# A change to a kernel

A Trainium2 kernel in raw Bass. Each change is traced through the code before it is run; then its result is given, and at the end why.

## The inputs

From the reference program:

~~~python
kernel_name = 'mk_hybrid_d1_jaxref_r8_4b864a'
~~~

The reference program's inputs, by name, type and shape:

~~~text
L0_attn_a_hidden_states: float32 [32, 256, 128]
L0_attn_a_Wq: float32 [128, 128]
L0_attn_a_bq: float32 [128]
L0_attn_a_Wk: float32 [128, 128]
L0_attn_a_bk: float32 [128]
L0_attn_a_Wv: float32 [128, 128]
L0_attn_a_bv: float32 [128]
L0_attn_a_rel_bias: float32 [32, 16]
L0_attn_b_qkv_proj: float32 [384, 128]
L0_attn_b_qkv_bias: float32 [384]
L0_attn_b_out_proj: float32 [128, 128]
L0_attn_b_out_bias: float32 [128]
L0_ffn_sg: float32 [352, 128]
L0_ffn_su: float32 [352, 128]
L0_ffn_sd: float32 [128, 352]
L0_ffn_rg: float32 [7, 352, 128]
L0_ffn_ru: float32 [7, 352, 128]
L0_ffn_rd: float32 [7, 128, 352]
L0_ffn_wr: float32 [7, 128]
L0_ffn_rb: float32 [7]
~~~

## The kernel

This version passes the check below. Parts that the changes do not touch are left out, as marked.

~~~python
import numpy as np
import concourse.bass as bass
from concourse import mybir
F32 = mybir.dt.float32
F32R = mybir.dt.float32r
BF16 = mybir.dt.bfloat16
I32 = mybir.dt.int32
U32 = mybir.dt.uint32
ALU = mybir.AluOpType
ACT = mybir.ActivationFunctionType
AX = mybir.AxisListType
P = 128
BATCH, SEQ, D = 32, 256, 128
HEADS, DH = 16, 8
BUCKETS = 32
ROUTED, INNER = 7, 352
CHUNK = 512
TOK = CHUNK // P
TOKENS = BATCH * SEQ
PASSES = TOKENS // CHUNK
GROUPS = HEADS // 4
UNITS = 2 * HEADS
EPS = 1e-5
MAGIC = float(0x5F3759DF)
# ... lines 25 to 31 stand in the diff
Z_RING, PT_RING, NM_RING = 4, 8, 8
DVE_COPIES = (3, 11, 19, 27)
BLOCK = CHUNK
# ... lines 35 to 41 stand in the diff
HIGH_Q, HIGH_K = (0, 1), (0, 2)
C_ID, C_IOTA = 0, P
C_RANK = C_IOTA + 8
C_IDS = C_RANK + 8
C_TAIL = C_IDS + 2 * 2 * TOK
C_HEAD = C_TAIL + TOK
C_KEPT = C_BEFORE = C_HEAD + 4
C_HOT = C_BEFORE + P
# ... lines 50 to 56 stand in the diff
    c[:, C_ID:C_ID + P] = np.eye(P)
    c[:, C_IOTA:C_IOTA + 8] = np.arange(8)
    c[:, C_RANK:C_RANK + 8] = REGION * np.arange(8)
# ... lines 60 to 79 left out
def block_constants():
    c = np.zeros((1, B_ALL), np.float32)
    e = np.arange(8)
    c[0, B_STEP:B_STEP + 16] = BLOCK * np.arange(16)
    c[0, B_UPTO:B_UPTO + 64] = (e[None, :] <= e[:, None]).reshape(-1)
# ... lines 85 to 90 stand in the diff
        self.kind, self.i = kind, i
        self.g = i if kind == "A" else i + PASSES
        self.first = isinstance(i, int) and i == 0
    def count(self, per, n):
        per = per if isinstance(per, dict) else {"A": per, "B": per}
        before = 0 if self.kind == "A" else PASSES * per["A"]
        return self.i * per[self.kind] + (CREDIT + before + n)
    def before(self, per, n=0):
        return self.count(per, -n)
class Block:
# ... lines 101 to 107 stand in the diff
        self.last = isinstance(i, int) and self.number == BLOCKS - 1
    def next(self):
        return Block(self.kind, self.i, self.k + 1)
    def previous(self):
# ... lines 112 to 120 stand in the diff
    "spread": {"sync": 4.0}, "vcopy": {"pool": 0.5},
    "keep": {"pool": 0.7}, "scores": {"pe": 0.45, "dve": 1.0, "act": 1.0}, "probs": {"pe": 0.6, "act": 0.6, "dve": 0.7},
    "mix": {"pe": 1.0, "dve": 0.45}, "context": {"pe": 0.3, "dve": 0.6, "pool": 0.4},
    "bscores": {"pe": 1.0, "dve": 1.4, "act": 0.65}, "bprobs": {"dve": 0.72}, "bmix": {"pe": 1.7, "dve": 0.6},
    "bturn": {"pe": 0.6, "act": 0.6}, "bout": {"pe": 1.25, "dve": 0.7},
    "begin": {"pool": 0.7}, "stats2": {"dve": 1.8}, "newton2": {"pool": 4.0}, "xn2": {"dve": 1.5}, "rows": {"pool": 1.2},
# ... lines 127 to 132 left out
FLOW = ("pe", "act", "dve", "pool", "sync")
# ... lines 134 to 261 left out
    last = UNITS + (LEAD["A"] if lead else 0)
# ... lines 263 to 287 left out
    return eng in WORK[step]
def order(kind, experts, units, head):
    left = {e: [] for e in FLOW}
    needs, tail = {}, {}
# ... lines 292 to 308 left out
    done, free, out = {}, {e: 0.0 for e in FLOW}, {e: [] for e in FLOW}
# ... lines 310 to 333 left out
def run_passes(engine, name, kind, experts, units, head, before=lambda: None, after=lambda: None):
    def run(steps, this, following, ahead):
        before()
        for group, step, n in steps[name]:
            if group == 0:
                experts(this, step, n)
            elif group == 2:
                head(ahead, step, n)
            elif step in ("scores", "probs") and n >= UNITS:
                units(ahead, step, n - UNITS)
            else:
                units(following, step, n)
        after()
# ... lines 347 to 352 left out
def spread(ap, axis, n):
    ap = ap.unsqueeze(axis)
    shape = list(ap.shape)
    shape[axis] = n
    return ap.broadcast_to(shape)
def program(nc, x, w_qk, b_qk, w_vvo, b_rows, rel, w_shared, w_routed, wd, wr, const, bconst, out):
    def sb(name, shape, dt=F32):
        return nc.alloc_sbuf_tensor(name, shape, dt)
    cst = sb("cst", [P, C_KEPT])
    ident = cst[:, C_ID:C_ID + P]
    bcst = sb("bcst", [1, B_ALL])
    before = sb("before", [P, P], BF16)
# ... lines 365 to 399 left out
    h1F = sb("h1F", [P, TOK, D])
    xo = sb("xo", [P, TOK, D])
    xs = sb("xs", [P, 2, TOK, ROW])
# ... lines 403 to 423 left out
    index = sb("index", [P, 2, TOK], I32)
# ... lines 425 to 428 left out
    needed = sb("needed", [1, 8])
    upto = sb("upto", [1, 8, 8])
    ends = sb("ends", [1, 8])
# ... lines 432 to 448 stand in the diff
    flip = probT[:, 1, 0:P]
    before_raw = probT[:, 1, P:2 * P]
    ws_raw = probT[:, 2:4, 0:INNER]
    BANKS = ("S0", "S1", "T0", "T1", "O", "E0", "E1", "Y")
    bank = {n: nc.alloc_psum_tensor(f"bank_{n}", [P, 512], F32) for n in BANKS}
# ... lines 454 to 457 left out
    x2 = nc.dram_tensor("x2", [TOKENS + BLOCK, D], F32).ap()
    regions = nc.dram_tensor("regions", [ROUTED * REGION + BLOCK, ROW], F32).ap()
    w_parts = nc.dram_tensor("w_parts", [2 * ROUTED, P, 2 * INNER], F32).ap()
    sem = nc.alloc_semaphore
    setup_landed, weights_landed = sem("setup_landed"), sem("weights_landed")
    trev_stored, bias_landed = sem("trev_stored"), sem("bias_landed")
    flipped, bias_ready = sem("flipped"), sem("bias_ready")
    setup_dve, setup_pe, setup_pool, spare_rows = sem("setup_dve"), sem("setup_pe"), sem("setup_pool"), sem("spare_rows")
    ws_landed, ws_cut = sem("ws_landed"), sem("ws_cut")
    raw_landed, part_ready, part_stored = sem("raw_landed"), sem("part_ready"), sem("part_stored")
    x_landed, moments1, rstd1, normed1 = sem("x_landed"), sem("moments1"), sem("rstd1"), sem("normed1")
    turned1, xnT_ready, qk_done, qk_high, qk_out = sem("turned1"), sem("xnT_ready"), sem("qk_done"), sem("qk_high"), sem("qk_out")
    v_done, v_out, v_copied = sem("v_done"), sem("v_out"), sem("v_copied")
    spread_landed = [sem(f"spread_landed_{g}") for g in range(GROUPS)]
    kept, scored, biased, exp_done = sem("kept"), sem("scored"), sem("biased"), sem("exp_done")
    transposed, copied_act, copied_dve = sem("transposed"), sem("copied_act"), sem("copied_dve")
    mixed, oT_ready, context_turned, context_out, h1_part = (
        sem("mixed"), sem("oT_ready"), sem("context_turned"), sem("context_out"), sem("h1_part"))
    b_scored, b_biased, b_exp, b_turned = sem("b_scored"), sem("b_biased"), sem("b_exp"), sem("b_turned")
    b_mixed, b_context, ctx_turned, ctxT_ready, b_outed, h1_done = (
        sem("b_mixed"), sem("b_context"), sem("ctx_turned"), sem("ctxT_ready"), sem("b_outed"), sem("h1_done"))
    h1F_ready, moments2, rstd2, normed2 = sem("h1F_ready"), sem("moments2"), sem("rstd2"), sem("normed2")
    rows_ready, turned2, xf_ready, xh_ready, xl_ready = (
        sem("rows_ready"), sem("turned2"), sem("xf_ready"), sem("xh_ready"), sem("xl_ready"))
    logits_done, lg_ready, gap_ready, e2_ready = sem("logits_done"), sem("lg_ready"), sem("gap_ready"), sem("e2_ready")
    marked, ranked, placed, indexed, tallied, scattered = (
        sem("marked"), sem("ranked"), sem("placed"), sem("indexed"), sem("tallied"), sem("scattered"))
    gate_done, th_ready, a_ready, up_done, h_ready = (
        sem("gate_done"), sem("th_ready"), sem("a_ready"), sem("up_done"), sem("h_ready"))
    down_done, summed, ended, xo_ready, stored = sem("down_done"), sem("summed"), sem("ended"), sem("xo_ready"), sem("stored")
# ... lines 488 to 498 stand in the diff
    CONTEXTS = A_ONLY(2 * GROUPS)
    BY_ACT = A_ONLY(UNITS - len(DVE_COPIES))
    BY_DVE = A_ONLY(len(DVE_COPIES))
    passed = {}
    def alone(eng):
        if eng not in passed:
            passed[eng] = sem(f"passed_{len(passed)}")
        eng.sem_inc(passed[eng], 1)
    def landed(p):
        return (p.i + 1) * 16 if p.kind == "A" else (p.i + 1) * 64 + 16 * PASSES
    def scattered_before(p):
        return CLEARED + p.g * (16 * 2 * TOK)
# ... lines 511 to 514 left out
    def wait_copy(eng, p, n):
        back = [m for m in range(UNITS) if copier(m) == copier(n)]
        upto = sum(m <= n for m in back) if n >= 0 else sum(m <= n + UNITS for m in back) - len(back)
# ... lines 518 to 521 left out
    def copy_probs(eng, copy, done, p, n):
        eng.wait_ge(transposed, p.count(A_ONLY(UNITS), n + 1))
        eng.wait_ge(mixed, p.count(CONTEXTS, (n - PT_RING) // 4 + 1))
        copy(probT[:, n % PT_RING, :], bank[f"T{n % 2}"][:, :]).then_inc(done, 1)
# ... lines 526 to 534 stand in the diff
    with nc.Block() as block:
        @block.sync
        def _(sp):
            sp.sem_inc(stored, 16)
# ... lines 539 to 546 left out
            sp.dma_start(bcst[:, :], bconst).then_inc(setup_landed, 16)
            def load(p):
                sp.wait_ge(normed1, p.before(1))
                sp.wait_ge(kept, p.before(1))
                if p.kind == "A":
                    src = x[bass.ds(p.i * CHUNK, CHUNK), :].rearrange("(t p) d -> p t d", p=P)
# ... lines 553 to 559 stand in the diff
                if step == "load" and not (p.kind == "A" and p.first):
                    load(p)
                elif step == "spread":
# ... lines 563 to 566 left out
                    for c in range(4):
                        for m, (dst, high) in enumerate(((qx, HIGH_Q), (kx, HIGH_K))):
                            src = (qk_hi if c in high else qk_lo)[32 * n:32 * n + 32, m, :]
                            sp.dma_start(dst[c:P:4, n, :].bitcast(F32), src.bitcast(F32)).then_inc(spread_landed[n], 16)
            def experts(p, step, n):
                if step == "raw":
                    sp.wait_ge(part_ready, p.count(A_ONLY(2), 0))
                    sp.dma_start(raw[:, :], w_routed[bass.ds(p.i, 1), :, :].rearrange("a p c -> (a p) c")
                                 ).then_inc(raw_landed, 16)
                elif step == "lay":
                    sp.wait_ge(part_ready, p.count(A_ONLY(2), 2))
                    sp.dma_start(w_parts[bass.ds(p.i, 1), :, :].rearrange("a p c -> (a p) c"),
# ... lines 579 to 586 left out
            sp.dma_start(bc[:, 0:width], bass.AP(b_rows.tensor, b_rows.offset, [[0, P], [1, width]])
                         ).then_inc(weights_landed, 16)
            sp.dma_start(router[:, 0:7], wr).then_inc(weights_landed, 16)
            sp.dma_start(wds[:, :, :], wd[ROUTED]).then_inc(weights_landed, 16)
# ... lines 591 to 594 left out
            skewed = bass.AP(trev_dram.tensor, trev_dram.offset, [[1, P], [512, HEADS], [1, 3 * P]])
            sp.dma_start(bias_a, skewed).then_inc(bias_landed, 16)
            for kind in "AB":
                run_passes(sp, "sync", kind, experts, units, head)
                layer = "AB".index(kind)
                sp.wait_ge(table_ready, layer + 1)
                sp.wait_ge(scattered, CLEARED + (layer + 1) * PASSES * 16 * 2 * TOK)
                sp.wait_ge(part_stored, 16 + 16 * 2 * ROUTED)
                for e in range(ROUTED):
                    at_row = sp.value_load(tails[0:1, e:e + 1], min_val=0, max_val=ROUTED * REGION - BLOCK)
# ... lines 605 to 627 stand in the diff
            for s in (kept, rstd1, rstd2, v_copied, h1_part, h1F_ready, rows_ready, xh_ready, xl_ready, part_ready):
                pool.sem_inc(s, CREDIT)
            steps = [0]
# ... lines 631 to 635 left out
            def then(instruction):
                mark_step(instruction)
                settle()
# ... lines 639 to 642 left out
            def rstd(k, done):
                v, yy, a, b = (rs[:, k, m, :] for m in range(4))
                then(pool.tensor_scalar(v, moments[:, k, :, 1], EPS, None, ALU.add))
                then(pool.tensor_scalar(yy.bitcast(I32), v.bitcast(I32), -0.5, MAGIC, ALU.mult, ALU.add))
                for m in range(NEWTON):
                    then(pool.tensor_tensor(a, yy, yy, ALU.mult))
                    then(pool.tensor_tensor(b, a, v, ALU.mult))
                    then(pool.tensor_scalar(a, b, -0.5, 1.5, ALU.mult, ALU.add))
                    last = pool.tensor_tensor(yy, yy, a, ALU.mult)
                    if m < NEWTON - 1:
                        then(last)
                last.then_inc(done, 1)
            def head(p, step, n):
                if step == "newton1":
                    pool.wait_ge(moments1, p.count(1, 1))
                    pool.wait_ge(normed1, p.before(1))
                    alone(pool)
# ... lines 660 to 675 left out
            def units(p, step, n):
                if step == "keep":
                    pool.wait_ge(x_landed, landed(p))
# ... lines 679 to 685 left out
                elif step == "context":
# ... lines 687 to 691 left out
                    pool.tensor_tensor(dst, dst, ctxt[:, n % 2, :, :], ALU.add).then_inc(h1_part, 1)
            def experts(p, step, n):
# ... lines 694 to 706 left out
                elif step == "rows":
# ... lines 708 to 712 left out
                    pool.tensor_scalar(ids[:, :, :], ids[:, :, :], float(CHUNK if p.kind == "A" else 4 * TOK), None, ALU.add
                                       ).then_inc(rows_ready, 1)
                elif step == "cut2":
                    if n == 0:
                        pool.wait_ge(xf_ready, p.count(1, 1))
                        pool.wait_ge(up_done, p.before(NT))
                        alone(pool)
                        pool.tensor_copy(xh[:, :], xf[:, :]).then_inc(xh_ready, 1)
                    else:
                        pool.wait_ge(xh_ready, p.count(1, 1))
                        alone(pool)
                        pool.tensor_tensor(xl[:, :], xf[:, :], xh[:, :].bitcast(F32), ALU.subtract).then_inc(xl_ready, 1)
                elif step == "scatter":
                    k, t = n // TOK, n % TOK
                    if n == 0:
# ... lines 728 to 730 left out
                        alone(pool)
                    pool.indirect_dma_start(
                        out=regions[:, :], out_offset=bass.IndirectOffsetOnAxis(ap=index[:, k, t:t + 1], axis=0),
                        in_=xs[:, k, t, :], in_offset=None).then_inc(scattered, 16)
                elif step == "part":
                    if n == 0:
                        pool.wait_ge(raw_landed, p.i * 16 + 16)
                        pool.wait_ge(part_stored, p.i * 16 + 16)
                        alone(pool)
                        pool.tensor_copy(part[:, 0, :], raw[:, :]).then_inc(part_ready, 1)
                    else:
                        pool.wait_ge(part_ready, p.count(A_ONLY(2), 1))
                        alone(pool)
                        pool.tensor_tensor(part[:, 1, :], raw[:, :], part[:, 0, :].bitcast(F32), ALU.subtract
# ... lines 745 to 774 stand in the diff
            pool.tensor_tensor(ws[:, :, 1, :], ws_raw, ws[:, :, 0, :].bitcast(F32), ALU.subtract).then_inc(ws_cut, 1)
            pool.wait_ge(weights_landed, 6 * 16)
            for kind in "AB":
                layer = "AB".index(kind)
# ... lines 779 to 784 stand in the diff
        def _(act):
            for s in (exp_done, copied_act, xnT_ready, qk_high, b_exp, ctxT_ready, xf_ready, e2_ready, th_ready, summed,
                      xbh_ready, b_th, y_ready):
                act.sem_inc(s, CREDIT)
            def head(p, step, n):
                half = "AB".index(p.kind)
                if step == "turn1":
                    act.wait_ge(turned1, p.count(1, 1))
                    act.wait_ge(v_done, p.before(1))
                    act.activation(xnT[:, :], bank["E0"][:, :], ACT.Copy).then_inc(xnT_ready, 1)
                elif step == "qk" and p.kind == "A":
# ... lines 796 to 799 left out
                    act.activation(qk_hi[:, n, :], bank[("E1", "E0")[n]][:, :], ACT.Identity, bias=bcol[:, half, n:n + 1]
                                   ).then_inc(qk_high, 1)
                elif step == "qk":
                    act.wait_ge(qk_done, p.count(2, n + 1))
                    act.wait_ge(b_scored, p.before(B_ONLY(GROUPS)))
                    if n == 0:
                        act.activation(qb[:, :], bank["E1"][:, :], ACT.Identity, bias=bcol[:, half, 0:1]).then_inc(qk_out, 1)
                    else:
                        for h in range(4):
                            src = bank["E0"][:, :].rearrange("p (t j m) -> p t j m", t=TOK, j=4)
# ... lines 810 to 828 left out
            def experts(p, step, n):
# ... lines 830 to 837 left out
                elif step == "gate":
                    lo, hi = TILES[n]
                    act.wait_ge(gate_done, p.count(NT, n + 1))
                    act.wait_ge(h_ready, p.count(NT, n - 1))
                    act.activation(th[0:hi - lo, n % 2, :], bank["E0"][0:hi - lo, :], ACT.Tanh, scale=0.5).then_inc(th_ready, 1)
# ... lines 843 to 854 left out
            def gate_of(b, n):
                lo, hi = TILES[n]
# ... lines 857 to 859 left out
                act.activation(th[0:hi - lo, k % 2, :], pair(k)[0][0:hi - lo, :], ACT.Tanh, scale=0.5).then_inc(b_th, 1)
            def high_of(b):
                act.wait_ge(x_turned, b.count(1, 1))
                act.wait_ge(b_up, b.count(NT, -NT))
                act.activation(xbh[b.k % 2][:, :], bank["E0"][:, :], ACT.Copy).then_inc(xbh_ready, 1)
            def sum_of(b):
                act.wait_ge(b_down, b.count(NT, NT))
                act.wait_ge(y_turned, b.count(1, 0))
                act.activation(y[:, :], bank["Y"][:, :], ACT.Copy).then_inc(y_ready, 1)
# ... lines 869 to 890 left out
        def _(dve):
# ... lines 892 to 898 left out
            dve.memset(tail[:, :, :], 0.0).then_inc(setup_dve, 1)
# ... lines 900 to 904 left out
            for half in range(2):
                dve.tensor_scalar(bcol[:, half, 0:1], bcol[:, half, 0:1], SCALE, None, ALU.mult).then_inc(setup_dve, 1)
                dve.tensor_scalar(proj[:, half, 0, :], proj[:, half, 0, :], SCALE, None, ALU.mult).then_inc(setup_dve, 1)
            dve.tensor_scalar(kcol[:, :], cst[:, C_HEAD:C_HEAD + 4], bcol[:, 1, 1:2], None, ALU.mult).then_inc(setup_dve, 1)
# ... lines 909 to 915 left out
            def then(instruction):
                mark_step(instruction)
                settle()
# ... lines 919 to 922 left out
            def moments_of(source, k, done):
# ... lines 924 to 928 left out
                last.then_inc(done, 1)
            def normalise(source, dst, k, done):
# ... lines 931 to 933 left out
                last.then_inc(done, 1)
            def head(p, step, n):
                if step == "stats1":
                    dve.wait_ge(x_landed, landed(p))
# ... lines 938 to 943 left out
                elif step == "qk":
# ... lines 945 to 950 left out
                    dve.scalar_tensor_tensor(out=qk_lo[:, n, :], in0=bank[("E1", "E0")[n]][:, :], scalar=bcol[:, half, n:n + 1],
                                             in1=qk_hi[:, n, :].bitcast(F32), op0=ALU.add, op1=ALU.subtract).then_inc(qk_out, 1)
                elif step == "v":
# ... lines 954 to 956 left out
                    dve.tensor_tensor(vnew[:, :, :], bank["E1"][:, :].rearrange("p (t d) -> p t d", t=TOK),
                                      spread(bc[:, m * P:(m + 1) * P], 1, TOK), ALU.add).then_inc(v_out, 1)
            def units(p, step, n):
# ... lines 960 to 977 left out
                elif step == "context":
# ... lines 979 to 982 left out
                    dve.tensor_tensor(ctxt[:, n % 2, :, :].rearrange("p t (j d) -> p (t j) d", d=DH), o[:, :, 0:DH],
                                      spread(rec[:, 0:8], 2, DH), ALU.mult).then_inc(context_out, 1)
                elif step == "bscores":
# ... lines 986 to 989 left out
                    dve.tensor_tensor(z[:, n, :].rearrange("p (h m) -> p h m", m=32), sc,
                                      spread(maxb[:, n, :], 2, 32), ALU.subtract).then_inc(b_biased, 1)
# ... lines 992 to 995 left out
                elif step == "bmix":
# ... lines 997 to 1000 left out
                    dve.tensor_tensor(ctxb[:, n, :].rearrange("p (h d) -> p h d", d=DH), o[:, :, 0:DH],
                                      spread(rec[:, :], 2, DH), ALU.mult).then_inc(b_context, 1)
                elif step == "bout":
# ... lines 1004 to 1006 left out
                    dve.tensor_tensor(h1[:, :, :], h1[:, :, :], o, ALU.add).then_inc(h1_done, 1)
            def route(p, n):
# ... lines 1009 to 1025 left out
                else:
                    dve.wait_ge(ranked, p.before(1))
                    dve.tensor_tensor(mark[:, :, :], hot2[:, 0, :, :], hot2[:, 1, :, :], ALU.add).then_inc(marked, 1)
            def experts(p, step, n):
# ... lines 1030 to 1045 left out
                elif step == "share":
# ... lines 1047 to 1056 left out
                    else:
# ... lines 1058 to 1060 left out
                        dve.tensor_scalar(xs[:, :, :, D], share[:, 1:3, :], 0.5, None, ALU.mult).then_inc(weighed, 1)
                elif step == "rank":
                    if n == 0:
                        dve.wait_ge(ranked, p.count(1, 1))
                        dve.tensor_tensor(place[:, :, :], bank["Y"][:, 0:8 * TOK].rearrange("p (t e) -> p t e", t=TOK),
                                          spread(cst[:, C_RANK:C_RANK + 8], 1, TOK), ALU.add).then_inc(placed, 1)
# ... lines 1067 to 1079 left out
                    else:
                        settle()
                        dve.tensor_tensor(so_far[:, :], so_far[:, :], in_pass[:, :], ALU.add).then_inc(tallied, 1)
                elif step == "gate":
                    lo, hi = TILES[n]
                    dve.wait_ge(th_ready, p.count(NT, n + 1))
                    a = th[0:hi - lo, n % 2, :]
                    dve.scalar_tensor_tensor(out=a, in0=a, scalar=1.0, in1=bank["E0"][0:hi - lo, :], op0=ALU.add,
                                             op1=ALU.mult).then_inc(a_ready, 1)
                elif step == "up":
                    lo, hi = TILES[n]
# ... lines 1091 to 1093 left out
                    dve.tensor_tensor(hid[0:hi - lo, n, :], th[0:hi - lo, n % 2, :], bank["E1"][0:hi - lo, :], ALU.mult
                                      ).then_inc(h_ready, 1)
                elif step == "end":
# ... lines 1097 to 1099 left out
                    dve.tensor_tensor(xo[:, :, :], bank["Y"][:, :].rearrange("p (t d) -> p t d", t=TOK), h1F[:, :, :], ALU.add
                                      ).then_inc(xo_ready, 1)
            def make_table(layer):
                dve.wait_ge(counted, layer + 1)
                count_afresh()
                then(dve.tensor_copy(found[:, :], bank["Y"][0:1, 0:8]))
                then(dve.tensor_tensor(steps16[:, :, :], spread(found[:, :], 2, 16), spread(bcst[:, B_STEP:B_STEP + 16], 1, 8),
                                       ALU.is_gt))
                then(dve.tensor_reduce(needed[:, :], steps16[:, :, :], AX.X, ALU.add))
                then(dve.tensor_tensor(upto[:, :, :], spread(needed[:, :], 1, 8),
                                       bcst[:, B_UPTO:B_UPTO + 64].rearrange("p (a b) -> p a b", a=8), ALU.mult))
                then(dve.tensor_reduce(ends[:, :], upto[:, :, :], AX.X, ALU.add))
                then(dve.tensor_tensor(past[:, :, :], spread(bcst[:, B_NUMBER:B_NUMBER + BLOCKS], 2, ROUTED),
# ... lines 1113 to 1125 stand in the diff
                dve.tensor_tensor(tails[:, :], found[:, :], bcst[:, B_BASE:B_BASE + 8], ALU.add).then_inc(table_ready, 1)
            def low_of(b):
                dve.wait_ge(xbh_ready, b.count(1, 1))
                dve.wait_ge(b_up, b.count(NT, -NT))
                dve.tensor_tensor(xbl[b.k % 2][:, :], bank["E0"][:, :], xbh[b.k % 2][:, :].bitcast(F32), ALU.subtract
                                  ).then_inc(xbl_ready, 1)
            def tile_of(b, n):
                lo, hi = TILES[n]
                k = NT * b.k + n
                gate, up = pair(k)
                a = th[0:hi - lo, k % 2, :]
                dve.wait_ge(b_th, b.count(NT, n + 1))
                dve.scalar_tensor_tensor(out=a, in0=a, scalar=1.0, in1=gate[0:hi - lo, :], op0=ALU.add, op1=ALU.mult
                                         ).then_inc(b_a, 1)
                dve.wait_ge(b_a, b.count(NT, n + 1))
                dve.wait_ge(b_up, b.count(NT, n + 1))
                dve.wait_ge(b_down, b.count(NT, n + 1 - NT))
# ... lines 1143 to 1151 stand in the diff
                tile_of(b, 0)
                if not b.last:
                    low_of(b.next())
                tile_of(b, 1)
                if not b.opens:
# ... lines 1157 to 1165 left out
        def _(pe):
            for s in (turned1, qk_done, v_done, scored, transposed, mixed, context_turned, b_scored, b_mixed, ctx_turned,
                      b_outed, turned2, logits_done, ranked, gate_done, up_done, down_done, ended, x_turned, b_gate, b_up,
                      b_down, y_turned):
# ... lines 1170 to 1173 left out
            pe.wait_ge(setup_pool, 2)
# ... lines 1175 to 1182 left out
            def turn(name, source, done):
                for t in range(TOK):
                    last = pe.transpose(bank[name][:, t * P:(t + 1) * P], source[:, t, 0:D], ident)
                last.then_inc(done, 1)
# ... lines 1187 to 1210 left out
            def units(p, step, n):
                if step == "scores":
# ... lines 1213 to 1218 left out
                    for t in range(2):
                        lo = b * SEQ + t * P
# ... lines 1221 to 1290 left out
            def experts(p, step, n):
# ... lines 1292 to 1302 left out
                elif step == "rank":
# ... lines 1304 to 1306 left out
                    last = pe.matmul(bank["Y"][:, 0:8 * TOK], ones[:, :], spread(so_far[:, :], 1, TOK), start=False, stop=False)
                    for t in range(TOK - 1):
                        last = pe.matmul(bank["Y"][:, 8 * (t + 1):8 * TOK], ones[:, :], spread(mark[:, t, :], 1, TOK - 1 - t),
                                         start=False, stop=(t == TOK - 2))
                    last.then_inc(ranked, 1)
                elif step == "gate":
                    lo, hi = TILES[n]
# ... lines 1314 to 1318 left out
                    product(bank["E0"][0:hi - lo, :], ws[:, 0, :, :], lo, hi, xh[:, :], xl[:, :]).then_inc(gate_done, 1)
                elif step == "up":
                    lo, hi = TILES[n]
# ... lines 1322 to 1326 left out
                    product(bank["E1"][0:hi - lo, :], ws[:, 1, :, :], lo, hi, xh[:, :], xl[:, :]).then_inc(up_done, 1)
                elif step == "down":
                    pe.wait_ge(h_ready, p.count(NT, NT))
                    pe.wait_ge(placed, p.count(1, 1))
                    for m, (lo, hi) in enumerate(TILES):
                        last = pe.matmul(bank["Y"][:, :], wds[0:hi - lo, m, :], hid[0:hi - lo, m, :], start=(m == 0),
                                         stop=(m == NT - 1))
                    last.then_inc(down_done, 1)
                elif step == "end":
                    pe.wait_ge(summed, p.count(1, 1))
                    for t in range(TOK):
# ... lines 1338 to 1351 stand in the diff
                x_hi, x_lo = xbh[b.k % 2][:, :], xbl[b.k % 2][:, :]
                product(gate[0:hi - lo, :], w[:, 0, :, :], lo, hi, x_hi, x_lo).then_inc(b_gate, 1)
                pe.wait_ge(b_h, b.count(NT, n - 1))
                product(up[0:hi - lo, :], w[:, 1, :, :], lo, hi, x_hi, x_lo).then_inc(b_up, 1)
            def down(b, n):
                lo, hi = TILES[n]
                pe.wait_ge(b_h, b.count(NT, n + 1))
                if n == 0:
                    pe.wait_ge(y_ready, b.count(1, 0))
                pe.matmul(bank["Y"][:, :], wdb[b.k % RING][0:hi - lo, n, :], hid[0:hi - lo, n, :], start=(n == 0),
                          stop=(n == NT - 1)).then_inc(b_down, 1)
            def turn_out(b):
                pe.wait_ge(y_ready, b.count(1, 1))
                pe.wait_ge(y_out, b.count(1, 0))
                for t in range(TOK):
                    last = pe.transpose(bank["E1"][:, t * P:(t + 1) * P], y[:, t * P:(t + 1) * P], ident)
                last.then_inc(y_turned, 1)
            def block_of(b):
                if b.opens:
                    turn_in(b)
                gate_and_up(b, 0)
                if not b.last:
                    turn_in(b.next())
                if not b.opens:
                    down(b.previous(), 2)
                gate_and_up(b, 1)
                if not b.opens:
# ... lines 1379 to 1385 left out
            for kind in "AB":
                layer = "AB".index(kind)
                run_passes(pe, "pe", kind, experts, units, head)
                pe.wait_ge(tallied, CREDIT + PASSES * (layer + 1))
                pe.wait_ge(xo_ready, CREDIT + PASSES * (layer + 1))
# ... lines 1391 to 1421 left out
~~~

## The check

Each version is built for the chip and then run in the instruction-level simulator with its race detector on. The run must end, and the outputs must be finite and agree with the reference within bounds. A version can fail by a data race, a semaphore race, a deadlock, NaN or inf, wrong values, a read of memory that it has not written, or a refusal by the build. The simulator fills memory that was never written with NaN and refuses most reads of bytes that still belong to an earlier tile.

## Change 1, to the kernel above

~~~diff
--- before.py
+++ after.py
@@ -25,7 +25,7 @@
 NEWTON = 3
 FAR = 3.0e38
 CREDIT = 8
-ADDED, CLEARED = 128, 64
+ADDED, CLEARED = 32, 64
 TILES = ((0, P), (P, 2 * P), (2 * P, INNER))
 NT = len(TILES)
 LEAD = {"A": 4, "B": 0}
@@ -35,7 +35,7 @@
 REGION = TOKENS + BLOCK
 BLOCKS = 2 * TOKENS // BLOCK + ROUTED - 1
 ROW = D + 2
-ROUND, RING = 6, 3
+ROUND, RING, ROW_RING, Y_RING = 6, 3, 6, 3
 VW = DH + 1
 SLOTS = 7
 SCALE = float(DH) ** -0.5
@@ -50,7 +50,8 @@
 C_FLIP = C_HOT + 512
 C_ALL = C_FLIP + P
 B_STEP, B_UPTO, B_NUMBER, B_ROWS, B_BASE = 0, 16, 80, 80 + BLOCKS, 80 + 2 * BLOCKS
-B_ALL = B_BASE + 8
+B_PAST = B_BASE + 8
+B_ALL = B_PAST + 4 * BLOCKS
 def constants():
     c = np.zeros((P, C_ALL), np.float32)
     p = np.arange(P)
@@ -85,6 +86,12 @@
     c[0, B_NUMBER:B_NUMBER + BLOCKS] = np.arange(BLOCKS)
     c[0, B_ROWS:B_ROWS + BLOCKS] = BLOCK * np.arange(BLOCKS)
     c[0, B_BASE:B_BASE + 8] = REGION * e
+    for layer in range(2):
+        for back in range(1, 3):
+            for b in range(BLOCKS):
+                r = (b - back) % Y_RING
+                rounds = layer * len(range(r, BLOCKS, Y_RING)) + len(range(r, max(b - back + 1, 0), Y_RING))
+                c[0, B_PAST + (2 * layer + back - 1) * BLOCKS + b] = ADDED + 64 * rounds
     return c
 class Pass:
     def __init__(self, kind, i):
@@ -101,7 +108,6 @@
     def __init__(self, kind, i, k):
         self.layer, self.k = "AB".index(kind), k
         self.number = i * ROUND + k
-        self.turn = i * (ROUND // RING) + k // RING
         self.g = self.number + BLOCKS * self.layer
         self.kind, self.i = kind, i
         self.opens = isinstance(i, int) and self.number == 0
@@ -112,9 +118,10 @@
         return Block(self.kind, self.i, self.k - 1)
     def count(self, per, n):
         return self.g * per + (CREDIT + n)
-    def landed(self, n):
-        full = len(range(self.k % RING, BLOCKS, RING)) * self.layer
-        return self.turn * (16 * n) + 16 * n * (full + 1)
+    def landed(self, ring, n):
+        full = len(range(self.k % ring, BLOCKS, ring)) * self.layer
+        turn = self.i * (ROUND // ring) + self.k // ring
+        return turn * (16 * n) + 16 * n * (full + 1)
 WORK = {
     "load": {"sync": 3.0}, "stats1": {"dve": 1.8}, "newton1": {"pool": 4.0}, "xn1": {"dve": 1.5},
     "turn1": {"pe": 0.6, "act": 0.6}, "qk": {"pe": 0.95, "act": 0.7, "dve": 0.7}, "v": {"pe": 1.25, "dve": 0.7},
@@ -432,17 +439,18 @@
     past = sb("past", [1, BLOCKS, ROUTED])
     gone = sb("gone", [1, BLOCKS, ROUTED])
     expert = sb("expert", [1, 2, BLOCKS])
+    gone_by = sb("gone_by", [1, BLOCKS])
     begins = sb("begins", [1, 2, BLOCKS])
-    table = sb("table", [1, 2, BLOCKS], I32)
+    table = sb("table", [1, 4, BLOCKS], I32)
     tails = sb("tails", [1, 8], I32)
     tail = sb("tail", [P, TOK, ROW])
-    rows = [sb(f"rows{k}", [P, TOK, ROW]) for k in range(3)]
+    rows = [sb(f"rows{k}", [P, TOK, ROW]) for k in range(ROW_RING)]
     wb = [sb(f"wb{k}", [P, 2, 2, INNER], F32R) for k in range(3)]
     wdb = [sb(f"wdb{k}", [P, NT, P]) for k in range(3)]
     xbh = [sb(f"xbh{k}", [P, CHUNK], F32R) for k in range(2)]
     xbl = [sb(f"xbl{k}", [P, CHUNK], F32R) for k in range(2)]
     y = sb("y", [P, CHUNK])
-    yrows = [sb(f"yrows{k}", [P, TOK, D]) for k in range(2)]
+    yrows = [sb(f"yrows{k}", [P, TOK, D]) for k in range(Y_RING)]
     trev = z[0:HEADS, 2, :]
     relb = z[0:BUCKETS, 3, 0:HEADS]
     hot = probT[0:BUCKETS, 0, 0:512]
@@ -488,11 +496,12 @@
     weighed = sem("weighed")
     vstep, pstep = sem("vstep"), sem("pstep")
     counted, table_ready, tail_landed = sem("counted"), sem("table_ready"), sem("tail_landed")
-    row_landed = [sem(f"row_landed_{k}") for k in range(3)]
+    row_landed = [sem(f"row_landed_{k}") for k in range(ROW_RING)]
     w_landed = [sem(f"w_landed_{k}") for k in range(3)]
     x_turned, xbh_ready, xbl_ready = sem("x_turned"), sem("xbh_ready"), sem("xbl_ready")
     b_gate, b_th, b_a, b_up, b_h, b_down = sem("b_gate"), sem("b_th"), sem("b_a"), sem("b_up"), sem("b_h"), sem("b_down")
-    y_ready, y_turned, y_out, added = sem("y_ready"), sem("y_turned"), sem("y_out"), sem("added")
+    y_ready, y_turned, y_out = sem("y_ready"), sem("y_turned"), sem("y_out")
+    added = [sem(f"added_{k}") for k in range(Y_RING)]
     A_ONLY = lambda n: {"A": n, "B": 0}
     B_ONLY = lambda n: {"A": 0, "B": n}
     V_COPIES = {"A": GROUPS, "B": 1}
@@ -526,9 +535,16 @@
     def positions(dram, i, j):
         v = dram[0:TOKENS, :].rearrange("(l c t j) d -> j l c t d", l=BATCH, c=PASSES, t=TOK)[j]
         return v[:, bass.ds(i, 1), :, :].rearrange("l a t d -> l (a t) d")
+    def wait_added(eng, b, back):
+        if not (isinstance(b.g, int) and b.g < back * Y_RING):
+            eng.wait_ge(added[b.k % Y_RING], b.landed(Y_RING, 4) + (ADDED - 64 * back))
+    def all_added(eng, layers):
+        for r in range(Y_RING):
+            eng.wait_ge(added[r], ADDED + 64 * layers * len(range(r, BLOCKS, Y_RING)))
     def blocks(engine, kind, run):
-        run(Block(kind, 0, 0))
-        with engine.Fori(0, (BLOCKS - 2) // ROUND) as i:
+        for k in range(1 + ROUND):
+            run(Block(kind, 0, k))
+        with engine.Fori(1, (BLOCKS - 2) // ROUND) as i:
             for k in range(1, 1 + ROUND):
                 run(Block(kind, i, k))
         run(Block(kind, (BLOCKS - 2) // ROUND, 1))
@@ -553,7 +569,7 @@
                     sp.dma_start(xin[:, :, :], src).then_inc(x_landed, 16)
                     return
                 if p.first:
-                    sp.wait_ge(added, ADDED + 64 * BLOCKS)
+                    all_added(sp, 1)
                 for j in range(4):
                     sp.dma_start(xin[32 * j:32 * j + 32, :, :], positions(x2, p.i, j)).then_inc(x_landed, 16)
             def head(p, step, n):
@@ -605,23 +621,32 @@
                     sp.dma_start(regions[bass.ds(at_row, BLOCK), :].rearrange("(p t) d -> p t d", t=TOK), tail[:, :, :]
                                  ).then_inc(tail_landed, 16)
                 sp.wait_ge(tail_landed, 16 * ROUTED * (layer + 1))
-                def fetch(b):
-                    r = b.k % 3
-                    sp.wait_ge(x_turned, b.count(1, -2))
-                    sp.wait_ge(y_out, b.count(1, -2))
-                    if not (b.opens and b.layer == 0):
-                        sp.wait_ge(added, b.g * 64 + (ADDED - 128))
-                    e = sp.value_load(table[0:1, 0, bass.ds(b.number, 1)], min_val=0, max_val=ROUTED - 1)
+                def fetch_rows(b):
+                    r = b.k % ROW_RING
+                    sp.wait_ge(x_turned, b.count(1, 1 - ROW_RING))
+                    sp.wait_ge(y_out, b.count(1, 1 - ROW_RING))
+                    wait_added(sp, b, ROW_RING // Y_RING)
+                    alone(sp)
                     row = sp.value_load(table[0:1, 1, bass.ds(b.number, 1)], min_val=0, max_val=ROUTED * REGION)
                     sp.dma_start(rows[r][:, :, :], regions[bass.ds(row, BLOCK), :].rearrange("(p t) d -> p t d", t=TOK)
                                  ).then_inc(row_landed[r], 16)
+                def fetch_weights(b):
+                    r = b.k % RING
                     sp.wait_ge(b_down, b.count(NT, -2 * NT))
+                    alone(sp)
+                    e = sp.value_load(table[0:1, 0, bass.ds(b.number, 1)], min_val=0, max_val=ROUTED - 1)
                     sp.dma_start(wb[r][:, :, :, :].rearrange("p u s c -> p u (s c)").bitcast(F32),
                                  w_parts[bass.ds(e * 2, 2), :, :].rearrange("u p c -> p u c")).then_inc(w_landed[r], 16)
                     sp.dma_start(wdb[r][:, :, :].rearrange("p n h -> p (n h)"),
                                  wd[bass.ds(e, 1), :, :, :].rearrange("a p n h -> (a p) (n h)")).then_inc(w_landed[r], 16)
+                def fetch(b):
+                    if b.opens:
+                        fetch_rows(b)
+                    if not b.last:
+                        fetch_rows(b.next())
+                    fetch_weights(b)
                 blocks(sp, kind, fetch)
-            sp.wait_ge(added, ADDED + 64 * 2 * BLOCKS)
+            all_added(sp, 2)
             sp.wait_ge(stored, 16 * (1 + PASSES + 4 * PASSES))
         @block.gpsimd
         def _(pool):
@@ -745,30 +770,34 @@
                                            ).then_inc(part_ready, 1)
             def add(b):
                 pool.wait_ge(y_out, b.count(1, 1))
-                pool.wait_ge(added, b.g * 64 + ADDED)
                 alone(pool)
+                for back in range(1, 3):
+                    past_it = pool.value_load(table[0:1, 1 + back, bass.ds(b.number, 1)], min_val=ADDED,
+                                              max_val=ADDED + 64 * 2 * BLOCKS)
+                    pool.wait_ge(added[(b.k - back) % Y_RING], past_it)
+                    alone(pool)
                 dram = x2 if b.layer == 0 else out
                 for t in range(TOK):
                     pool.indirect_dma_start(
-                        out=dram, out_offset=bass.IndirectOffsetOnAxis(ap=rows[b.k % RING][:, t, D + 1:D + 2].bitcast(I32), axis=0),
-                        in_=yrows[b.k % 2][:, t, :], in_offset=None, compute_op=ALU.add).then_inc(added, 16)
+                        out=dram, out_offset=bass.IndirectOffsetOnAxis(ap=rows[b.k % ROW_RING][:, t, D + 1:D + 2].bitcast(I32), axis=0),
+                        in_=yrows[b.k % Y_RING][:, t, :], in_offset=None, compute_op=ALU.add).then_inc(added[b.k % Y_RING], 16)
             pool.wait_ge(setup_landed, 6 * 16)
             pool.wait_ge(setup_dve, 6)
             pool.tensor_copy(tail[:, :, D + 1:D + 2].bitcast(I32), cst[:, C_TAIL:C_TAIL + TOK].unsqueeze(2)).then_inc(setup_pool, 1)
             pool.memset(ones[:, :], 1.0).then_inc(setup_pool, 1)
             pool.wait_ge(setup_pool, 2)
             pool.tensor_scalar(index[:, 0, :], tail[:, :, D + 1].bitcast(I32), float(ROUTED * REGION - TOKENS), None, ALU.add
-                               ).then_inc(spare_rows, 1)
-            pool.wait_ge(spare_rows, 1)
+                               ).then_inc(setup_pool, 1)
+            pool.wait_ge(setup_pool, 3)
             for t in range(TOK):
                 pool.indirect_dma_start(
                     out=regions[:, :], out_offset=bass.IndirectOffsetOnAxis(ap=index[:, 0, t:t + 1], axis=0),
                     in_=tail[:, t, :], in_offset=None).then_inc(scattered, 16)
-            for dram in (x2, out):
-                for t in range(TOK):
-                    pool.indirect_dma_start(
-                        out=dram, out_offset=bass.IndirectOffsetOnAxis(ap=tail[:, t, D + 1:D + 2].bitcast(I32), axis=0),
-                        in_=tail[:, t, 0:D], in_offset=None).then_inc(added, 16)
+            for n, done in enumerate(added + added + [spare_rows, spare_rows]):
+                t = n % TOK
+                pool.indirect_dma_start(
+                    out=(x2, out)[n // TOK], out_offset=bass.IndirectOffsetOnAxis(ap=tail[:, t, D + 1:D + 2].bitcast(I32), axis=0),
+                    in_=tail[:, t, 0:D], in_offset=None).then_inc(done, 16)
             pool.wait_ge(ws_landed, 16)
             pool.tensor_copy(ws[:, :, 0, :], ws_raw).then_inc(ws_cut, 1)
             pool.wait_ge(ws_cut, 1)
@@ -779,6 +808,9 @@
                 first_id = C_IDS + layer * 2 * TOK
                 pool.tensor_copy(ids[:, :, :], cst[:, first_id:first_id + 2 * TOK].rearrange("p (k t) -> p k t", k=2))
                 run_passes(pool, "pool", kind, experts, units, head, count_afresh, settle)
+                pool.wait_ge(spare_rows, 32)
+                for r in range(Y_RING):
+                    pool.wait_ge(added[r], ADDED)
                 pool.wait_ge(stored, 16 * (1 + PASSES) if kind == "A" else 16 * (1 + PASSES + 4 * PASSES))
                 blocks(pool, kind, add)
         @block.scalar
@@ -1113,13 +1145,21 @@
                                        spread(ends[:, 0:ROUTED], 1, BLOCKS), ALU.is_ge))
                 then(dve.tensor_tensor(gone[:, :, :], past[:, :, :], spread(needed[:, 0:ROUTED], 1, BLOCKS), ALU.mult))
                 then(dve.tensor_reduce(expert[:, 0, :], past[:, :, :], AX.X, ALU.add))
-                then(dve.tensor_reduce(begins[:, 0, :], gone[:, :, :], AX.X, ALU.add))
-                then(dve.scalar_tensor_tensor(out=begins[:, 1, :], in0=begins[:, 0, :], scalar=-float(BLOCK),
+                then(dve.tensor_reduce(gone_by[:, :], gone[:, :, :], AX.X, ALU.add))
+                then(dve.scalar_tensor_tensor(out=begins[:, 1, :], in0=gone_by[:, :], scalar=-float(BLOCK),
                                               in1=bcst[:, B_ROWS:B_ROWS + BLOCKS], op0=ALU.mult, op1=ALU.add))
                 then(dve.scalar_tensor_tensor(out=begins[:, 0, :], in0=expert[:, 0, :], scalar=float(REGION),
                                               in1=begins[:, 1, :], op0=ALU.mult, op1=ALU.add))
                 then(dve.tensor_scalar(expert[:, 1, :], expert[:, 0, :], float(ROUTED - 1), None, ALU.min))
                 then(dve.tensor_scalar(begins[:, 1, :], begins[:, 0, :], float(ROUTED * REGION), None, ALU.min))
+                for back in range(1, 3):
+                    lo = B_PAST + (2 * layer + back - 1) * BLOCKS
+                    number = bcst[:, B_NUMBER:B_NUMBER + BLOCKS]
+                    then(dve.scalar_tensor_tensor(out=begins[:, 0, :], in0=gone_by[:, :], scalar=float(back - 1), in1=number,
+                                                  op0=ALU.add, op1=ALU.is_lt))
+                    then(dve.scalar_tensor_tensor(out=begins[:, 0, :], in0=begins[:, 0, :], scalar=-64.0,
+                                                  in1=bcst[:, lo:lo + BLOCKS], op0=ALU.mult, op1=ALU.add))
+                    then(dve.tensor_copy(table[:, 1 + back, :], begins[:, 0, :]))
                 then(dve.tensor_copy(table[:, 0, :], expert[:, 1, :]))
                 then(dve.tensor_copy(table[:, 1, :], begins[:, 1, :]))
                 then(dve.memset(so_far[:, :], 0.0))
@@ -1143,9 +1183,9 @@
                 dve.tensor_tensor(hid[0:hi - lo, n, :], a, up[0:hi - lo, :], ALU.mult).then_inc(b_h, 1)
             def rows_of(b):
                 dve.wait_ge(y_turned, b.count(1, 1))
-                dve.wait_ge(added, b.g * 64 + (ADDED - 64))
-                dve.tensor_tensor(yrows[b.k % 2][:, :, :], bank["E1"][:, :].rearrange("p (t d) -> p t d", t=TOK),
-                                  spread(rows[b.k % RING][:, :, D], 2, D), ALU.mult).then_inc(y_out, 1)
+                wait_added(dve, b, 1)
+                dve.tensor_tensor(yrows[b.k % Y_RING][:, :, :], bank["E1"][:, :].rearrange("p (t d) -> p t d", t=TOK),
+                                  spread(rows[b.k % ROW_RING][:, :, D], 2, D), ALU.mult).then_inc(y_out, 1)
             def block_of(b):
                 if b.opens:
                     low_of(b)
@@ -1338,14 +1378,14 @@
                         last = pe.transpose(bank["Y"][:, t * P:(t + 1) * P], total[:, t * P:(t + 1) * P], ident)
                     last.then_inc(ended, 1)
             def turn_in(b):
-                pe.wait_ge(row_landed[b.k % RING], b.landed(1))
+                pe.wait_ge(row_landed[b.k % ROW_RING], b.landed(ROW_RING, 1))
                 pe.wait_ge(xbl_ready, b.count(1, 0))
-                turn("E0", rows[b.k % RING], x_turned)
+                turn("E0", rows[b.k % ROW_RING], x_turned)
             def gate_and_up(b, n):
                 lo, hi = TILES[n]
                 gate, up = pair(NT * b.k + n)
                 if n == 0:
-                    pe.wait_ge(w_landed[b.k % RING], b.landed(2))
+                    pe.wait_ge(w_landed[b.k % RING], b.landed(RING, 2))
                     pe.wait_ge(xbl_ready, b.count(1, 1))
                 pe.wait_ge(b_a, b.count(NT, n - 1))
                 w = wb[b.k % RING]
~~~

### Trace

1. The hunks in order:
- Constants: ADDED goes from 128 to 32. ROW_RING=6, Y_RING=3 and the B_PAST rows of `bcst` are new.
- Block: `turn` moves into `landed(ring, n)`.
- Buffers: `gone_by` is new, `table` has 4 rows, `rows` goes from 3 to 6 and `yrows` from 2 to 3.
- Semaphores: `row_landed` becomes 6, and `added` becomes a list of 3.
- Helpers: `wait_added` and `all_added` are new. `blocks` unrolls k=0..6, then Fori from 1.
- sync: the fetch splits into `fetch_rows` (one block ahead) and `fetch_weights`.
- pool: `add` waits on table values. The startup DMAs spread over `added` and `spare_rows`, and `index` signals `setup_pool`.
- vector: `make_table` writes table rows 2 and 3, and `rows_of` uses the new rings.
- tensor: `turn_in` uses rows modulo 6.

2. Loop coverage. BLOCKS = 32 + 6 = 38, and (38-2)//6 = 6. The unrolled part gives blocks 0..6, Fori i=1..5 gives 7..36, and the last run is 6*6+1 = 37. Each block runs once. Both 3 and 6 divide ROUND, so `b.k % ring` equals number % ring. For k=7 (the next of k=6), ring 6 gives slot 1 and turn i+1, which is right.

3. Startup counts. `added + added + [spare_rows, spare_rows]` has 8 entries: n=0..3 go to x2 and 4..7 to out. Each `added[r]` gets 2*16 = 32 = ADDED, and `spare_rows` gets 32. Pool waits for all of them before `blocks`. The third `setup_pool` increment follows `pool.wait_ge(setup_pool, 2)`, so `pe.wait_ge(setup_pool, 2)` keeps its meaning.

4. Is yrows reused too early? `wait_added(dve, b, 1)` in layer 0, block 3: turn=1, landed=128, so the wait is 128+32-64 = 96, which is startup plus block 0. Layer B block 0: full=13, landed=896, wait 864 = 32+64*13, all of ring 0 (0,3,...,36). Block 2 of layer B has full=12 and waits 800. These are exact.

5. Is rows reused too early? Block 6: `wait_added(sp, b, 2)` gives landed=192 and a wait of 96, so block 0's adds are done. `y_out` count(1,-5) = 6+8-5 = 9 also means block 0. At the layer change 38%6 = 2, so layer B block 0 takes slot 0, whose last user is block 36, only two blocks back, and the per-block wait misses it. `all_added(sp, 1)` in the first B load comes earlier on sync and needs every layer A add. That closes it.

6. Can a wait be met by the wrong increments? Ring r gets block b's increments only after `pool.wait_ge(y_out, b.count(1, 1))`. That increment follows the vector wait for block b-3 on the same ring. So b-3 is complete before b is issued, and the sync wait for b-6 or a pool wait for b-4 cannot be filled by later DMAs. The Trainium skill's warning on DMAs sharing a semaphore (DMA page) is met: every wait for a block's adds is for a full group of four.

7. Could fetch deadlock? `fetch(b)` gets rows b+1, needing adds of b-5, then weights b, needing `b_down` 3g+2, which is block b-3's end. Both lie in the past of block b. Block 37 skips the next rows. No cycle appears.

8. Table lifetime. Pool's `value_load` follows `y_out`, which vector raises after `make_table`, whose copies to rows 2 and 3 go through `then`. Sync waits on `table_ready`. `begins[:, 0, :]` is overwritten only after the min into `begins[:, 1, :]`, and `expert` is untouched. The layer B rewrite follows all layer A adds through the sync load. Loaded values stay at or above 32, because a subtraction of 64 happens only if block b-back is at or after gone_by, hence rounds >= 1.

9. Space. Three rows of 2080 B, one yrows of 2048 B and about 1.1 KiB of small items come to near 9.3 KiB per partition. Most allocations are left out, so the total cannot be formed. The number of live registers for the extra `value_load` calls is also not visible.

10. Which adds does pool now leave unordered? Old: `pool.wait_ge(added, b.g * 64 + ADDED)` held each block until all earlier ones ended. New, back=1: the flag is gone_by < number. If true, the wait drops by 64, to b-4 on that ring. For real blocks this means b and b-1 have the same expert, so their tokens appear in one region once each, assuming a token's two choices differ. Only the last block of an expert has tail rows, so spare tokens do not repeat inside a real expert. At an expert's first block the flag is false and the wait covers b-1. Back=2 is likewise, and b-3 is covered by step 6.

11. What of blocks past the used ones? Let T = sum of `needed`. For number >= T every expert is past, so expert=7, gone_by=T, and begins = 7*REGION + (b-T)*512, which the min clips to `ROUTED * REGION`. All such blocks therefore load the same 512 rows. Startup filled those from `tail`, with ids from `C_TAIL`, the same ids that startup uses to clear x2 and out. So every unused block adds to the same spare rows of x2 or out.

12. Block T: T < T is false, so it waits for T-1. Block T+1: T < T+1 is true, so its wait is lowered to T-3. Back=2 waits T-1. Nothing waits for block T: vector waited for T-2 on its own ring, sync for older blocks, and `y_out` says nothing about the adds of T. Adds of T and T+1 are unordered accumulates on identical DRAM rows. With T=35 this is blocks 35 and 36, and 37 with both as well.

13. Does T <= 36 occur? T = sum of ceil(n_e/512) with sum n_e = 16384. For random routing the excess over 32 lies in 1..6 around 3.5, so at least two unused blocks are likely in one of two layers. The weights in those rows are zero (`dve.memset(tail[:, :, :], 0.0)`) and positions reads 0:TOKENS only, so values would survive. The Trainium skill says an accumulating DMA beside another access of the same bytes must wait for the earlier semaphore, and that nothing orders DMAs on one queue.

14. Could the detector miss it? Four adds of one block fly together on one dram in the passing code, so it does not treat an indirect target as the whole tensor. It either resolves rows, which exposes step 12, or passes over them. The lines do not decide this.

15. Weighing: rings, counts, table lifetime and startup close. The one fault is the same-expert test applied to unused blocks, which drops the order between accumulates on the spare rows. It depends on T and on the detector resolving indirect rows. The forecast is a data race in DRAM; next likeliest is a pass, since the values are unharmed.

Verdict before the run: it fails with a data race (chance of passing: 48 in 100).

### Result

The version failed with a data race.

~~~text
RaceCondition: Single-core race (core 0)
READ(x2) without proper synchronization with prior op WRITE(x2) that updates added_2 to 752, but this READ only waited on added_2 >= 736. Both are SDMA packets (numbered per (queue, engine) ring, over the whole run, in the order their producers registered them): prior is packet #280 on SWDGE queue 0 (qPoolDynamic) engine 0; current is packet #284 on SWDGE queue 0 (qPoolDynamic) engine 0: same ring (engine 0), but no packet from #280 up to (not including) #284 carries DMB, and a bit on the later packet itself orders nothing before it. Remedy: DMB on the earlier packet (or one between them) if t [cut]
Prior Instruction I-3030 :  PL DMACopy out=[dt.float32@x2_set:[[128, 8704], [1, 128]]] in=[dt.float32@yrows2_set:[[512, 128], [1, 128]], dt.int32@rows5_set+129:[[520, 128], [1, 1]], R[Pool_last_index_3028]] queue=qPoolDynamic mode=Copy oob_is_err=True cce_op=AluOpType.add single_packet=False ant_dge_precooked=False  update:S[added_2]+=16
Current Instruction I-3080 :  PL DMACopy out=[dt.float32@x2_set:[[128, 8704], [1, 128]]] in=[dt.float32@yrows0_set:[[512, 128], [1, 128]], dt.int32@rows0_set+129:[[520, 128], [1, 1]], R[Pool_last_index_3078]] queue=qPoolDynamic mode=Copy oob_is_err=True cce_op=AluOpType.add single_packet=False ant_dge_precooked=False  update:S[added_0]+=16
~~~

## Trying a fix

Step 12 found it, with its T=35 case. In layer A, `added_2` reaching 752 is 32+64*11+16, block 35's first add (`rows5`, `yrows2`); block 36 (`rows0`, `yrows0`) waited for 736. Both are unused, so `make_table` must not subtract 64 there. The remedy text is cut.

~~~diff
--- before.py
+++ after.py
@@ -1153,4 +1153,6 @@
                 then(dve.tensor_scalar(expert[:, 1, :], expert[:, 0, :], float(ROUTED - 1), None, ALU.min))
                 then(dve.tensor_scalar(begins[:, 1, :], begins[:, 0, :], float(ROUTED * REGION), None, ALU.min))
+                then(dve.tensor_scalar(expert[:, 0, :], expert[:, 0, :], float(ROUTED), float(BLOCKS), ALU.is_ge, ALU.mult))
+                then(dve.tensor_tensor(gone_by[:, :], gone_by[:, :], expert[:, 0, :], ALU.add))
                 for back in range(1, 3):
                     lo = B_PAST + (2 * layer + back - 1) * BLOCKS
~~~

For an unused block `gone_by` becomes T+38, above every number, so both flags are 0 and pool waits for the two blocks before it in full. Real blocks keep their lowered waits. `expert[:, 0, :]` and the old `gone_by` have no printed reader afterwards, and `then` orders the two new steps. No space is added. The remaining risk is a second fault in layer B, which the stopped run had not shown. Chance of passing: 86 in 100.

The patched version passed the check.

The run confirms that full waits for the unused blocks remove the race, and on these inputs it showed no second fault behind it in layer B; the patched version was not run on a chip. The patch cures the fault. It gives up only the overlap between adds of unused blocks, while real blocks keep their lowered waits. Multiplying each back's flag by a test of `expert` below `ROUTED` would serve as well.

## Why change 1 failed

The rule is the Trainium skill's, on its DMA page: an accumulating DMA reads its destination and writes it later, so it must wait for the semaphore of an earlier DMA on the same bytes. Before the change, `pool.wait_ge(added, b.g * 64 + ADDED)` held every block until all earlier adds had ended, unused blocks included.

On a chip an addition could be lost, but `tail` is zero outside its id column, so the weights and every addend are zero, and the printed reads of `x2` use only `dram[0:TOKENS, :]`.

The trace in hindsight. The forecast was right, and by the true cause. Steps 11 and 12 decided it. Step 12's example of T=35 fits the printed pair and is likely the real count, since a smaller T would have shown an earlier pair first.

One figure is off. Step 9 says "near 9.3 KiB"; 3·2080 + 2048 + 608 + 304 + 152 = 9352 B, about 9.1 KiB. Nothing rests on it. Step 13's "nothing orders DMAs on one queue" is too wide: within one ring a later write comes after an earlier read. It is a read or a write after an earlier write that has no order there, and that is the case in the message.

Step 13 guessed at the routing; the result shows that at least two blocks were unused in layer A. Step 14 left the detector's reach open. It does flag such adds, and the patched version, which passes with the relaxed wait inside real experts, suggests that it resolves the rows. Step 9's unseen space total and registers did not stop the build.

To carry over. When a wait before accumulating DMAs is relaxed because blocks of one group touch different rows, check the padding blocks that are clipped to one shared region: there the group test holds while the rows are the same.
